# A change to a kernel

A Trainium2 kernel in raw Bass. Each change is traced through the code before it is run; then its result is given, and at the end why.

## The inputs

From the reference program:

~~~python
kernel_name = 'mk_vit_tower_d1_tok_img1024_r4_b313bd'
~~~

The reference program's inputs, by name, type and shape:

~~~text
x: float32 [16, 256, 256, 1]
L0_tok_Wa: float32 [1024, 1]
L0_tok_ba: float32 [1]
L0_tok_Wd1: float32 [3072, 3]
L0_tok_bd1: float32 [3]
L0_tok_Wd2: float32 [12288, 3]
L0_tok_bd2: float32 [3]
L0_tok_Wd3: float32 [49152, 3]
L0_tok_bd3: float32 [3]
L0_attn_Wq: float32 [16, 16, 256]
L0_attn_bq: float32 [16, 16]
L0_attn_Wk: float32 [16, 16, 256]
L0_attn_bk: float32 [16, 16]
L0_attn_Wv: float32 [16, 16, 256]
L0_attn_bv: float32 [16, 16]
L0_ffn_router_w1: float32 [256, 128]
L0_ffn_router_w2: float32 [128, 16]
L0_ffn_w1: float32 [16, 256, 512]
L0_ffn_w2: float32 [16, 256, 512]
L0_ffn_w3: float32 [16, 512, 256]
~~~

## The kernel

This version passes the check below. Parts that the changes do not touch are left out, as marked.

~~~python
import math
from contextlib import ExitStack
import concourse.bass as bass
from concourse import mybir
ALU = mybir.AluOpType
ACT = mybir.ActivationFunctionType
AX = mybir.AxisListType
F32 = mybir.dt.float32
F32R = mybir.dt.float32r
F16 = mybir.dt.float16
BF16 = mybir.dt.bfloat16
I32 = mybir.dt.int32
U32 = mybir.dt.uint32
P = 128
BIG = -3.0e38
EPS = 1e-5
class Chain:
    def __init__(self, eng, sem, per, run):
        self.eng, self.sem, self.per, self.base, self.n = eng, sem, per, run * per, 0
    def step(self, ins):
        ins.then_inc(self.sem, 1)
        self.n += 1
    def wait(self):
        self.eng.wait_ge(self.sem, self.base + self.n)
    def end(self):
        assert self.n == self.per, (self.n, self.per)
def build_program(nc, x, Wa, ba, Wd1, bd1, Wd2, bd2, Wd3, bd3, Wq, bq, Wk, bk, Wv, bv, rw1, rw2, w1, w2, w3, out):
    B, S, D, _ = x.shape
    H, HD, _ = Wq.shape
    E, _, F = w1.shape
    RH = rw1.shape[1]
    TT = S // P
    KT = D // P
    NT = B * TT
    J = H // 2
    CAP = -(-512 * 2 // E)
    IT = 4
    G = S // 8
    assert (P, KT, TT, H * HD, RH, IT * G) == (128, 2, 2, D, 128, P)
    h_dram = nc.dram_tensor("h_scratch", [B * S, D], F32, kind="Internal").ap()
    hn_dram = nc.dram_tensor("normed_scratch", [B * S, D], F32, kind="Internal").ap()
    q_dram = nc.dram_tensor("q_scratch", [2, 2, KT * P, S], F32, kind="Internal").ap()
    k_dram = nc.dram_tensor("k_scratch", [2, 2, KT * P, S], F32, kind="Internal").ap()
    with ExitStack() as ctx:
        sb = lambda n, s, d=F32: ctx.enter_context(nc.sbuf_tensor(n, s, d))
        ident = sb("ident", [P, P])
        rh = sb("router_hidden", [P, B * S])
        with ExitStack() as early:
            sbe = lambda n, s, d=F32: early.enter_context(nc.sbuf_tensor(n, s, d))
# ... lines 50 to 53 left out
        with ExitStack() as mid:
            sbm = lambda n, s, d=F32: mid.enter_context(nc.sbuf_tensor(n, s, d))
            qf = [sbm("q_hi", [P, 2, S], F32R), sbm("q_lo", [P, 2, S], F32R)]
            WT = {}
# ... lines 58 to 63 left out
            QS0, KS0 = sbm("q_stack0", [P, J, 2, S], F32R), sbm("k_stack0", [P, J, S], F32R)
            V10 = sbm("v_ones0", [P, 2, H, 3 * HD + 1], BF16)
            hacc = sbm("hacc", [P, NT, D])
            identb = sbm("identb", [P, P], BF16)
            maskS = sbm("maskS", [P, 1, P], BF16)
            maskT = sbm("maskT", [P, 1, P], BF16)
            front(nc, x, Wa, ba, [Wd1, Wd2, Wd3], [bd1, bd2, bd3], Wq, Wk, Wv, bq, bk, bv, rw1, WT, hacc, rh, q_dram, k_dram, hn_dram,
                  out, ident, identb, h_dram, maskS, maskT, (qf, kf, xT, hn1, vf, QS0, KS0, V10), rw2, (w1, w2, w3), sel, (B, S, D, H, HD, E, CAP))
        experts(nc, rh, sel, w1, w2, w3, hn_dram, out, ident, (B, S, D, E, F, CAP))
class Selection:
# ... lines 74 to 93 left out
def top_step(c, V, sel, r, i, rounds):
    k, part = divmod(i, 3)
    src = (sel.wk if k else sel.L)[r]
    new = sel.top[:, r, 8 * k:8 * k + 8]
    if part < 2:
        c.wait()
    if part == 0:
        c.step(V.max(new, src[:]))
    elif part == 1:
        if k == 0:
            c.step(V.tensor_scalar(sel.nm[:, r:r + 1], sel.top[:, r, 0:1], -1.0, None, ALU.mult))
        c.step(V.max_index(sel.ix[:, r, 8 * k:8 * k + 8], new, src[:]))
    elif k < rounds - 1:
        c.step(V.match_replace(sel.wk[r][:], new, src[:], BIG))
def top_round(c, V, sel, r, k, rounds):
    for part in range(3):
        top_step(c, V, sel, r, 3 * k + part, rounds)
def slot_rows(V, sel, r, pos, done):
    for i in range(2):
        h = slice(64 * i, 64 * i + 64)
        V.tensor_tensor(sel.idx[h, r], pos[h].rearrange("p (j i e) -> p j i e", j=4, i=2)[:, :, i], sel.base[h, r], ALU.add).then_inc(done, 1)
def slot_weights(V, sel, r, turned, done):
    for i in range(2):
        h = slice(64 * i, 64 * i + 64)
        V.tensor_copy(sel.ws[h, r], turned[h].rearrange("p (j i e) -> p j i e", j=4, i=2)[:, :, i]).then_inc(done, 1)
def top_weights(c, V, sel, r, done):
    c.step(V.reciprocal(sel.Z[:, r:r + 1], sel.Z[:, r:r + 1]))
    c.wait()
    c.step(V.tensor_scalar(sel.et[:, r], sel.et[:, r], sel.Z[:, r:r + 1], None, ALU.mult))
    c.wait()
    c.step(V.tensor_reduce(sel.tot[:, r:r + 1], sel.et[:, r:r + 1], AX.X, ALU.add))
    c.wait()
    c.step(V.tensor_scalar(sel.tot[:, r:r + 1], sel.tot[:, r:r + 1], 1e-9, None, ALU.add))
    c.wait()
    c.step(V.reciprocal(sel.tot[:, r:r + 1], sel.tot[:, r:r + 1]))
    c.wait()
    V.tensor_scalar(sel.wt[:, r], sel.et[:, r:r + 1].broadcast_to([P, 2, sel.et.shape[2]]), sel.tot[:, r:r + 1], None, ALU.mult).then_inc(done, 1)
def front(nc, x, Wa, ba, Wd, bd, Wq, Wk, Wv, bq, bk, bv, rw1, WT, hacc, rh, q_dram, k_dram, hn_dram, out, ident, identb, h_dram, maskS,
          maskT, shared, rw2, wexp, sel, dims):
    B, S, D, H, HD, E, CAP = dims
    J = H // 2
    NT = B * S // P
    NB = 12
    NG = 4
    VW = 3 * HD + 1
    RING = 4
    LN1, XT, QP, KP, VP_, EX, MT, LN2, HT, RT = -36, -21, -18, -16, -12, 22, 13, 42, 53, 58
    FIRST, LAST = LN1, 12 * (B - 1) + RT + 1
    CUT = (-18, -6)
    SYN3 = (-5, -2, 1, 4)
    IT, GR = 4, S // 8
    NTL = B // IT
    with ExitStack() as ctx:
        sb = lambda n, s, d=F32: ctx.enter_context(nc.sbuf_tensor(n, s, d))
        sem = lambda n: ctx.enter_context(nc.semaphore("a_" + n))
        ps = lambda n, s, d=F32: ctx.enter_context(nc.psum_tensor(n, s, d))
        qf, kf, xT, hn1, vf, QS0, KS0, V10 = shared
        shift = sb("log_2048", [P, 1])
        mhalf = sb("minus_half", [P, 2])
        mx = [sb(f"row_max{i}", [P, 2, H]) for i in range(2)]
        rden = [sb(f"rden{i}", [P, 8]) for i in range(2)]
        bqk = sb("bqk", [P, 2, 2])
        bvb = sb("bv_bcast", [P, D])
        rw1s = sb("rw1s", [P, 2, P])
        st = [[sb(f"stats{n}_{i}", [P, 2, 6]) for i in range(2)] for n in range(2)]
        mv = [[sb(f"mean_var{n}_{i}", [P, 2, 2]) for i in range(2)] for n in range(2)]
        ye = [[sb(f"var_eps{n}_{i}", [P, 2]) for i in range(2)] for n in range(2)]
        yp = [[sb(f"rstd_pow{n}_{i}", [P, 2]) for i in range(2)] for n in range(2)]
        yy = [[sb(f"rstd{n}_{i}", [P, 2]) for i in range(2)] for n in range(2)]
        with ExitStack() as first:
            tb = lambda n, s, d=F32: first.enter_context(nc.sbuf_tensor(n, s, d))
            X = [tb(f"x_tile{i}", [P, 8, D]) for i in range(2)]
            su_a = tb("col_sum_a", [P, 8, D // 2])
            di_a = tb("col_dif_a", [P, 8, D // 2])
            wlev = [tb(f"wband{l}", [P, 3, (8 >> l) * (D >> l) * 3]) for l in (1, 2, 3)]
            sudi = tb("col_sum_dif", [P, 2, 8, D // 2])
            su, di = sudi[:, 0], sudi[:, 1]
            junk = sudi[:].rearrange("p s r c -> p (s r c)")[:, 0:3 * 4 * D // 2].rearrange("p (b n) -> p b n", b=3)
            vs = tb("v_scaled", [P, 2, D // 4])
            wlow = tb("wlow", [P, D // 8])
            part = tb("part", [P, 10])
            bias = tb("bias", [P, 10])
            gsc = tb("gate_scale", [P, 10])
            osc = tb("out_scale", [P, 10])
            z = tb("z", [P, 10])
            ez = tb("ez", [P, 10])
            m3 = tb("m3", [P, 3])
            s4 = tb("s4", [P, 4])
            gate = tb("gate", [P, 10])
            ngate = tb("ngate", [P, 10])
            blk = tb("same_image", [P, P])
            tick = tb("tick_split", [P, 1])
            wraw = tb("wraw", [P, 3, 2, D])
            band, low, Y = [], [], []
            for i in range(2):
                band.append([tb(f"band{l}_{i}", [P, 3, 8 >> l, D >> l]) for l in (1, 2, 3)])
                low.append([tb(f"low{l}_{i}", [P, 8 >> l, D >> l]) for l in (1, 2, 3)])
                Y.append(tb(f"rec_tile{i}", [P, 8, D]))
            diag = tb("gate_diag", [P, 6, P])
        QS, KS, V1 = [QS0], [KS0], [V10]
        for i in range(1, RING):
            QS.append(sb(f"q_stack{i}", [P, J, 2, S], F32R))
            KS.append(sb(f"k_stack{i}", [P, J, S], F32R))
            V1.append(sb(f"v_ones{i}", [P, 2, H, VW], BF16))
        hn2 = sb("hn2", [P, 2, D])
        mT = [sb("negmax_hi", [H, S], F32R), sb("negmax_lo", [H, S], F32R)]
        on = sb("attn_norm", [P, 2, D])
        hn2T = sb("hn2T", [P, 2, S])
        PT0 = [[sb(f"probs_k0_{x}_{i}", [P, 4, S], F16) for x in range(2)] for i in range(3)]
        PT1 = [[sb(f"probs_k1_{x}_{i}", [P, 4, P], F16) for x in range(2)] for i in range(3)]
        pf = [sb(f"probs_full{i}", [P, 512]) for i in range(3)]
        SR = [ps(f"scores_ps{i}", [P, 512]) for i in range(2)]
        TR = [ps(f"scoresT_ps{i}", [P, 512]) for i in range(2)]
        OP = ps("out_ps", [P, 512])
        MA, MB = ps("mix_a_ps", [P, 2, 256]), ps("mix_b_ps", [P, 2, 256])
        DP = ps("vector_ps", [P, 512])
        O = OP[:, 0:8 * VW].rearrange("p (t h c) -> p t h c", t=2, c=VW)
        osum = [DP[:, 128 * i:128 * i + 128].rearrange("p (t h d) -> p t h d", t=2, d=HD) for i in range(2)]
        xh = [DP[:, 280 + 2 * n:282 + 2 * n] for n in range(2)]
        uu = [DP[:, 284 + 2 * n:286 + 2 * n] for n in range(2)]
        ww = [DP[:, 288 + 2 * n:290 + 2 * n] for n in range(2)]
        (c_in, rw1_in, filled, stack_filled, ln1_done, ln2_done, xT_ps, xT_hi, xT_lo, q_ps, k_ps, v_ps, q_hi, k_hi, q_lo, k_lo,
         v_sum, v_hi, v_rest, v_mid, v_done, q_written, k_written, s_ps, s_max, m_ps, m_hi, m_lo, m_in, st_ps, exp_done, pa_done,
         pb_done, pc_done, o_ps, o_left, o_done, h_done, h_out, hn_out, hT_ps, hT_done, rh_ps, rh_done) = (sem(n) for n in (
             "c_in", "rw1_in", "filled", "stack_filled", "ln1_done", "ln2_done", "xT_ps", "xT_hi", "xT_lo", "q_ps", "k_ps",
             "v_ps", "q_hi", "k_hi", "q_lo", "k_lo", "v_sum", "v_hi", "v_rest", "v_mid", "v_done", "q_written", "k_written", "s_ps",
             "s_max", "m_ps", "m_hi", "m_lo", "m_in", "st_ps", "exp_done", "pa_done", "pb_done", "pc_done", "o_ps", "o_left", "o_done", "h_done",
             "h_out", "hn_out", "hT_ps", "hT_done", "rh_ps", "rh_done"))
        ln = [sem("ln1_step"), sem("ln2_step")]
        pw = [sem("ln1_pow"), sem("ln2_pow")]
        stack_in = [sem(f"stack_in{i}") for i in range(RING)]
        zsum = OP
        wps = [SR[0][:].rearrange("p (k d) -> p k d", k=2), SR[1][:].rearrange("p (k d) -> p k d", k=2), MA[:]]
        x_in = [sem(f"x_in{i}") for i in range(2)]
        rec_out = [sem(f"rec_out{i}") for i in range(2)]
        (w_in, ws_in, bias_in, wqkv_in, const0, const_done, part_done, z_ready, arg_ready, exp_ready, gate_done, diag_done, low_done, syn_ps, syn_left, tiles_split, split_chain, h_in,
         tc, wt_ps, wt_hi, wt_lo) = (sem(n) for n in (
             "w_in", "small_w_in", "bias_in", "wqkv_in", "const0", "const_done", "part_done", "z_ready", "arg_ready", "exp_ready", "gate_done", "diag_done", "low_done", "syn_ps", "syn_left",
             "tiles_split", "split_chain", "h_in", "tok_chain", "wt_ps", "wt_hi", "wt_lo"))
        (rw2_in, rw2_done, base_done, hid_done, lg_ps, lists_done, ex_done, et_done, pos_ps, idx_done, w_done, w_ps, ws_done, top_chain) = (
            sem("s_" + n) for n in ("rw2_in", "rw2_done", "base_done", "hid_done", "lg_ps", "lists_done", "ex_done", "et_done", "pos_ps",
                                    "idx_done", "w_done", "w_ps", "ws_done", "top_chain"))
        (w0_hi, w0_lo) = (sem("s_w0_hi"), sem("s_w0_lo"))
        w0_in = [sem(f"s_w0_in{m}") for m in range(3)]
        rows0_in = [sem(f"s_rows0_in{j}") for j in range(4)]
        SILU, LOAD, SHIFT, RAW, LOGITS, TOP = 150, 181, 182, 186, 193, 197
        ROUNDS = CAP // 8
        LISTS = TOP + 20
        xv = x.rearrange("b (g i) w c -> (b g) (i w c)", i=8)
        hv = h_dram.rearrange("(p i) w -> p (i w)", i=8)
        block = ctx.enter_context(nc.Block())
        A, V, G = nc.scalar, nc.vector, nc.gpsimd
        ok = lambda b: 0 <= b < B
        tiles = lambda b: slice(2 * b, 2 * b + 2)
        heads_of = lambda t: t.rearrange("p t (h d) -> p t h d", d=HD)
        v_part = lambda b, x: V1[b % 4][:, :, :, x * HD:(x + 1) * HD]
        def due(t, off):
            b, r = divmod(t - off, 12)
            return (b, r) if ok(b) else (-1, -1)
        def probs(b, x, n):
            g, y = n // 3, n % 3
            r = (NG * b + g) % 3
            return PT1[r][x][:] if y == 2 else PT0[r][x][:, 2 * y:2 * y + 2, :]
        def analysis(c, eng, src, low, band, su, di):
            for l in range(3):
                R, C = 8 >> l, D >> l
                s_, d_ = su[:, 0:R, 0:C // 2], di[:, 0:R, 0:C // 2]
                pr = src[:].rearrange("p r (c two) -> p r c two", two=2)
                c.wait()
                c.step(eng.tensor_tensor(s_, pr[:, :, :, 0], pr[:, :, :, 1], ALU.add))
                if eng is nc.gpsimd:
                    c.wait()
                c.step(eng.tensor_tensor(d_, pr[:, :, :, 0], pr[:, :, :, 1], ALU.subtract))
                c.wait()
                sp_ = s_.rearrange("p (r two) c -> p r two c", two=2)
                dp_ = d_.rearrange("p (r two) c -> p r two c", two=2)
                for dst, a, op in ((low[l][:], sp_, ALU.add), (band[l][:, 0], sp_, ALU.subtract),
                                   (band[l][:, 1], dp_, ALU.add), (band[l][:, 2], dp_, ALU.subtract)):
                    if eng is nc.gpsimd:
                        c.wait()
                    c.step(eng.tensor_tensor(dst, a[:, :, 0], a[:, :, 1], op))
                src = low[l]
        @block.gpsimd
        def _(g):
            def clear(p, k):
                if k < 4:
                    G.memset(QS[p][:, 2 * k:2 * k + 2].bitcast(F32), 0.0).then_inc(stack_filled, 1)
                else:
                    G.memset(KS[p][96:P].bitcast(F32), 1.0).then_inc(stack_filled, 1)
                g.wait_ge(stack_filled, 5 * p + k + 1)
            def rstd(n, b):
                g.wait_ge(ln[n], 8 * b + 4)
                if b >= 2:
                    g.wait_ge(ln[n], 8 * (b - 2) + 8)
                G.tensor_scalar(ye[n][b % 2][:], mv[n][b % 2][:, :, 1], EPS, 1.0, ALU.add, ALU.mult).then_inc(pw[n], 1)
                g.wait_ge(pw[n], 2 * b + 1)
                G.tensor_tensor(yp[n][b % 2][:], ye[n][b % 2][:], mhalf[:], ALU.pow).then_inc(pw[n], 1)
            def probs_lo(b, n):
                N = NB * b + n
                g.wait_ge(pa_done, N + 1)
                G.tensor_tensor(probs(b, 1, n), pf[N % 3][:].rearrange("p (a q) -> p a q", a=4 if n % 3 == 2 else 2),
                                probs(b, 0, n), ALU.subtract).then_inc(pc_done if n % 3 == 2 else pb_done, 1)
            def tile(t):
                g.wait_ge(x_in[t % 2], 16 * (t // 2 + 1))
                if t >= 2:
                    g.wait_ge(syn_left, 4 * (t - 1))
                analysis(c, nc.gpsimd, X[t % 2], low[t % 2], band[t % 2], su_a, di_a)
                c.wait()
                nc.gpsimd.memset(tick[:], 0.0).then_inc(tiles_split, 1)
            def ticks(t0, t1):
                for t in range(t0, t1):
# ... lines 305 to 356 left out
                    if r == 0:
                        g.wait_ge(o_done, NG * (b + 1))
                        G.tensor_tensor(hacc[:, tiles(b), :], hacc[:, tiles(b), :], on[:], ALU.add).then_inc(h_done, 1)
            nc.gpsimd.memset(ident[:], 0.0).then_inc(const0, 1)
            nc.gpsimd.memset(maskS[:], 0.0).then_inc(const0, 1)
# ... lines 362 to 386 left out
        def _(sp):
            def written(b, x, dram, src, low, done):
                sp.wait_ge(low, 2 * (b + 1))
                if b >= 2:
                    sp.wait_ge(stack_in[(b - 2) % RING], 192 * ((b - 2) // RING + 1))
                for x in range(2):
                    sp.dma_start(dram[b % 2, x].rearrange("(f p) q -> p f q", p=P), src[x][:].bitcast(F32)).then_inc(done, 16)
            def stacked(b, dram, stack, done, parts):
                if b >= RING:
                    sp.wait_ge(st_ps, NB * (b - RING + 1))
                else:
                    sp.wait_ge(stack_filled, 5 * (b + 1))
                sp.wait_ge(done, 32 * (b + 1))
                src = dram[b % 2].rearrange("x (j a d) q -> a x d j q", a=2, d=HD)
                for a in range(2):
                    for i, x in enumerate(parts):
                        row = 48 * a + 16 * i
                        dst = stack[b % RING][row:row + HD]
                        sp.dma_start((dst[:, :, a, :] if stack is QS else dst).bitcast(F32), src[a, x]).then_inc(stack_in[b % RING], 16)
            sp.dma_start(X[0][:].rearrange("p i w -> p (i w)"), xv[0:P]).then_inc(x_in[0], 16)
            n = 0
# ... lines 408 to 425 left out
            def tile(t):
                sp.wait_ge(syn_left, 4 * (t + 1))
                sp.dma_start(hv[t * P:(t + 1) * P], Y[t % 2][:].rearrange("p i w -> p (i w)")).then_inc(rec_out[t % 2], 16)
                sp.wait_ge(rec_out[t % 2], 16 * (t // 2 + 1))
                sp.dma_start(hacc[:, 8 * t:8 * t + 8, :],
                             h_dram.rearrange("(n p) w -> p n w", p=P)[:, 8 * t:8 * t + 8, :]).then_inc(h_in, 16)
# ... lines 432 to 483 left out
        def _(pe):
            def project(m, bank, o, done):
                W = WT[m]
                n = 0
                for kt in range(2):
                    for wi, xi in ((0, 0), (0, 1), (1, 0)):
                        if m == "v":
                            lhsT, rhs = xT[xi][:, kt, o * P:(o + 1) * P], W[wi][:, kt, :]
                        else:
                            lhsT, rhs = W[wi][:, kt, o * P:(o + 1) * P], xT[xi][:, kt, :]
                        ins = pe.matmul(bank[:, o, :], lhsT, rhs, start=(n == 0), stop=(n == 5))
                        n += 1
                if o:
                    ins.then_inc(done, 1)
            def scores(b, n):
                q, k = QS[b % RING], KS[b % RING]
                if n == 0:
                    pe.wait_ge(stack_in[b % RING], 192 * (b // RING + 1))
                if n >= 2 or b:
                    pe.wait_ge(s_max, NB * b + n - 1)
                bank = SR[n % 2]
                if n < 4:
                    for x in range(4):
                        j, a = 2 * n + x // 2, x % 2
                        pe.matmul(bank[:, x * P:(x + 1) * P], q[0:96, j, a, 0:P], k[0:96, j, 0:P],
                                  start=(x == 0), stop=False, skip_group_check=True)
                    ins = pe.matmul(bank[:].rearrange("p (a k) -> p a k", a=4), identb[:], maskS[:].broadcast_to([P, 4, P]),
                                    start=False, stop=True, skip_group_check=True)
                else:
                    j = n - 4
                    for a in range(2):
                        pe.matmul(bank[:, a * S:(a + 1) * S], q[0:96, j, a, P:S], k[0:96, j, :],
                                  start=(a == 0), stop=False, skip_group_check=True)
                    ins = pe.matmul(bank[:].rearrange("p (a k) -> p a k", a=2)[:, :, P:S], identb[:], maskS[:].broadcast_to([P, 2, P]),
                                    start=False, stop=True, skip_group_check=True)
                ins.then_inc(s_ps, 1)
            def exp_scores(b, n):
                q, k = QS[b % RING], KS[b % RING]
                if n == 0:
                    pe.wait_ge(m_in, 32 * (b + 1))
                if n >= 2 or b:
                    pe.wait_ge(exp_done, NB * b + n - 1)
                bank, g, y = TR[n % 2], n // 3, n % 3
                if y < 2:
                    j = 2 * g + y
                    pe.matmul(bank[:], k[0:98, j, 0:P], q[0:98, j, :, :].rearrange("p a q -> p (a q)"),
                              start=True, stop=False, skip_group_check=True)
                    ins = pe.matmul(bank[:].rearrange("p (a q) -> p a q", a=2)[:, :, 0:P], identb[:], maskT[:].broadcast_to([P, 2, P]),
                                    start=False, stop=True, skip_group_check=True)
                else:
                    for x in range(2):
                        j = 2 * g + x
                        pe.matmul(bank[:].rearrange("p (x a q) -> p x a q", x=2, a=2)[:, x], k[0:98, j, P:S], q[0:98, j, :, P:S],
                                  start=(x == 0), stop=False, skip_group_check=True)
                    ins = pe.matmul(bank[:].rearrange("p (a k) -> p a k", a=4), identb[:], maskT[:].broadcast_to([P, 4, P]),
                                    start=False, stop=True, skip_group_check=True)
                ins.then_inc(st_ps, 1)
            def times_v(b, g, part):
                K = NG * b + g
                if g == 0 and part == 0:
                    pe.wait_ge(v_done, b + 1)
                if part == 0:
                    pe.wait_ge(pb_done, 8 * b + 2 * g + 2)
                    if K:
                        pe.wait_ge(o_left, 2 * K)
                    todo = [(0, h) for h in range(4)]
                else:
                    pe.wait_ge(pc_done, NG * b + g + 1)
                    todo = [(1, h) for h in range(4)]
                for t, h in todo:
                    n, last = 0, 2 * (t + 1) - 1
                    for kt in range(t + 1):
                        for x in range(2):
                            src = PT1[K % 3][x][:, h, :] if kt else PT0[K % 3][x][:, h, t * P:(t + 1) * P]
                            ins = pe.matmul(O[:, t, h, :], src, V1[b % 4][:, kt, 4 * g + h, :], start=(n == 0), stop=(n == last))
                            n += 1
                if part:
                    ins.then_inc(o_ps, 1)
            def tile(t):
                pe.wait_ge(part_done, t + 1)
                if t:
                    pe.wait_ge(z_ready, t)
                pe.matmul(zsum[:, 0:10], blk[:], part[:], start=True, stop=True).then_inc(arg_ready, 1)
            def synth(t, k):
                n = 4 * t + k
                if k == 0:
                    pe.wait_ge(low_done, t + 1)
                    pe.wait_ge(diag_done, 6 * (t + 1))
                if n >= 2:
                    pe.wait_ge(syn_left, n - 1)
                i, j = k // 2, k % 2
                terms = ((ident[:], low[t % 2][0][:]), (diag[:, 3 * i], band[t % 2][0][:, 0]), (diag[:, 1 + 3 * j], band[t % 2][0][:, 1]),
                         (diag[:, 2 + 3 * ((i + j) % 2)], band[t % 2][0][:, 2]))
                for m, (lhsT, src) in enumerate(terms):
                    ins = pe.matmul(TR[n % 2][:], lhsT, src.rearrange("p r c -> p (r c)"), start=(m == 0), stop=(m == 3))
                ins.then_inc(syn_ps, 1)
            def ticks(t0, t1):
                for t in range(t0, t1):
                    if 0 <= t - LOGITS < 4:
                        n = t - LOGITS
                        pe.wait_ge(hid_done, n + 1)
                        if n == 0:
                            pe.wait_ge(rw2_done, 9)
                            pe.wait_ge(s_max, NB * B)
                        for b in (2 * n, 2 * n + 1):
                            ins = pe.matmul(SR[0][:, 0:S], sel.rw2p[:, b], rh[:, b * S:(b + 1) * S], start=(b == 0), stop=(b == 7))
                        if n == 3:
                            ins.then_inc(lg_ps, 1)
                    if t == LISTS + 1:
                        pe.wait_ge(lists_done, 1)
                        pe.transpose(SR[1][:, 0:P], sel.ixf[:, 0].rearrange("p i s -> p (i s)"), ident[:]).then_inc(pos_ps, 1)
                    if 221 <= t < 224:
                        n = t - 221
                        pe.wait_ge(hid_done, 5 + n)
                        if n == 0:
                            pe.wait_ge(top_chain, 1)
                        for b in (2 * n, 2 * n + 1):
                            pe.matmul(SR[0][:, 0:S], sel.rw2p[:, b], rh[:, (8 + b) * S:(9 + b) * S], start=(b == 0), stop=False)
                    if t == 230:
                        pe.wait_ge(hid_done, 8)
                        pe.matmul(SR[0][:, 0:S], sel.rw2p[:, 6], rh[:, 14 * S:15 * S], start=False, stop=True).then_inc(lg_ps, 1)
                    if t == 232:
                        pe.wait_ge(w_done, 1)
                        pe.wait_ge(idx_done, 2)
                        pe.transpose(SR[1][:, P:2 * P], sel.wt[:, 0].rearrange("p i s -> p (i s)"), ident[:]).then_inc(w_ps, 1)
                    if t in SYN3:
                        synth(3, SYN3.index(t))
                    if t == EX:
                        pe.wait_ge(syn_left, 16)
                        pe.wait_ge(filled, 6)
                    f = t // 12
                    b, r = due(t, 0)
                    if b >= 0:
                        scores(b, r)
# ... lines 618 to 624 left out
                    if r == 0:
# ... lines 626 to 628 left out
                        if b:
                            pe.wait_ge(rh_done, b)
                        for kt in range(2):
                            ins = pe.matmul(MA[:, 0, :], rw1s[:, kt, :], hn2T[:, kt, :], start=(kt == 0), stop=(kt == 1))
                        ins.then_inc(rh_ps, 1)
                    b, r = due(t, XT)
                    if r == 0:
# ... lines 636 to 638 left out
                        for tt in range(2):
                            for kt in range(2):
                                ins = pe.transpose(MA[:, kt, tt * P:(tt + 1) * P], hn1[:, tt, kt * P:(kt + 1) * P], ident[:])
                        ins.then_inc(xT_ps, 1)
                    b, r = due(t, MT)
# ... lines 644 to 672 left out
                    if r == 0:
# ... lines 674 to 678 left out
                        for tt in range(2):
                            for kt in range(2):
                                ins = pe.transpose(MB[:, kt, tt * P:(tt + 1) * P], hn2[:, tt, kt * P:(kt + 1) * P], ident[:])
                        ins.then_inc(hT_ps, 1)
            pe.wait_ge(const_done, 4 + IT)
            pe.wait_ge(wqkv_in, 48)
            for i in range(3):
                for ft in range(2):
                    for kt in range(2):
                        ins = pe.transpose(wps[i][:, kt, ft * P:(ft + 1) * P], wraw[:, i, ft, kt * P:(kt + 1) * P], ident[:])
                ins.then_inc(wt_ps, 1)
            def synths(t):
                for k in range(3):
                    synth(t, k)
                tile(t + 1)
                synth(t, 3)
# ... lines 695 to 704 left out
        def _(act):
            def exps(b, n):
                N = NB * b + n
                act.wait_ge(st_ps, N + 1)
                if N >= 3:
                    B0, n0 = divmod(N - 3, NB)
                    if n % 3 == 2:
                        act.wait_ge(pc_done, NG * B0 + n0 // 3 + 1)
                    else:
                        act.wait_ge(pb_done, 8 * B0 + 2 * (n0 // 3) + n0 % 3 + 1)
                A.activation(pf[N % 3][:], TR[n % 2][:], ACT.Exp, bias=shift[:], scale=float(HD) ** -0.5).then_inc(exp_done, 1)
            def probs_hi(b, n):
                N = NB * b + n
                act.wait_ge(exp_done, N + 1)
                if n % 3 == 0 and N // 3 >= 3:
                    act.wait_ge(o_ps, N // 3 - 2)
                A.activation(probs(b, 0, n), pf[N % 3][:].rearrange("p (a q) -> p a q", a=4 if n % 3 == 2 else 2),
                             ACT.Copy).then_inc(pa_done, 1)
            def parts_hi(b, m, bank, full, dst, sent, done):
                act.wait_ge(full, b + 1)
                if b:
                    act.wait_ge(sent, 32 * b)
                for ft in range(2):
                    A.activation(dst[0][:, ft, :], bank[:, ft, :], ACT.Identity, bias=bqk[:, m, ft:ft + 1]).then_inc(done, 1)
            def gates(t):
                act.wait_ge(z_ready, t + 1)
                A.activation(ez[:], z[:], ACT.Exp).then_inc(exp_ready, 1)
            def diagonals(t):
                act.wait_ge(gate_done, t + 1)
                for k in range(6):
                    A.activation(diag[:, k], ident[:], ACT.Copy, scale=(gate, ngate)[k // 3][:, 7 + k % 3:8 + k % 3]).then_inc(diag_done, 1)
            def synth_left(t, k):
                act.wait_ge(syn_ps, 4 * t + k + 1)
                if t >= 2 and k == 0:
                    act.wait_ge(rec_out[t % 2], 16)
                i, j = k // 2, k % 2
                A.activation(Y[t % 2][:].rearrange("p (r i) (c j) -> p i j r c", i=2, j=2)[:, i, j],
                             TR[(4 * t + k) % 2][:].rearrange("p (r c) -> p r c", r=4), ACT.Copy).then_inc(syn_left, 1)
# ... lines 743 to 799 left out
                        if b >= 4:
                            act.wait_ge(o_ps, NG * (b - 3))
                        A.activation(v_part(b, 0), heads_of(vf), ACT.Copy).then_inc(v_hi, 1)
                    if r == 5:
                        act.wait_ge(v_rest, b + 1)
                        A.activation(v_part(b, 1), heads_of(vf), ACT.Copy).then_inc(v_mid, 1)
                    b, r = due(t, HT + 1)
                    if r == 0:
                        act.wait_ge(hT_ps, b + 1)
                        if b:
                            act.wait_ge(rh_ps, b)
                        A.activation(hn2T[:], MB[:], ACT.Copy).then_inc(hT_done, 1)
                    b, r = due(t, RT + 1)
                    if r == 0:
                        act.wait_ge(rh_ps, b + 1)
                        A.activation(rh[:, b * S:(b + 1) * S], MA[:, 0, :], ACT.Copy).then_inc(rh_done, 1)
            for i, m in enumerate("qkv"):
                act.wait_ge(wt_ps, i + 1)
                A.activation(WT[m][0][:], wps[i], ACT.Copy).then_inc(wt_hi, 1)
            def synths_left(t):
                for k in range(3):
                    synth_left(t, k)
                gates(t + 1)
                synth_left(t, 3)
                diagonals(t + 1)
            gates(0)
            diagonals(0)
            synths_left(0)
            act.wait_ge(c_in, 16 * 3)
            act.wait_ge(filled, 3)
            ticks(FIRST, CUT[0])
            synths_left(1)
            ticks(CUT[0], CUT[1])
            synths_left(2)
            ticks(CUT[1], LAST + 1)
        @block.vector
        def _(v):
            def max_scores(b, n):
                v.wait_ge(s_ps, NB * b + n + 1)
                if n == 0 and b >= 2:
                    v.wait_ge(m_ps, b - 1)
                m = mx[b % 2]
                if n < 4:
                    V.tensor_reduce(m[:, 0, 4 * n:4 * n + 4], SR[n % 2][:].rearrange("p (a k) -> p a k", a=4), AX.X,
                                    ALU.max).then_inc(s_max, 1)
                else:
                    j = n - 4
                    V.tensor_reduce(m[:, 1, 2 * j:2 * j + 2], SR[n % 2][:].rearrange("p (a k) -> p a k", a=2), AX.X,
                                    ALU.max).then_inc(s_max, 1)
            def parts_lo(b, m, bank, full, src, done):
                v.wait_ge(full, 2 * (b + 1))
                for ft in range(2):
                    V.scalar_tensor_tensor(src[1][:, ft, :], bank[:, ft, :], bqk[:, m, ft:ft + 1],
                                           src[0][:, ft, :].bitcast(F32), ALU.add, ALU.subtract).then_inc(done, 1)
            def outputs(b, g):
                K = NG * b + g
                v.wait_ge(o_ps, K + 1)
                if K >= 2:
                    v.wait_ge(o_done, K - 1)
                V.tensor_reduce(osum[K % 2], O[:, :, :, 0:3 * HD].rearrange("p t h (x d) -> p t h d x", d=HD), AX.X,
                                ALU.add).then_inc(o_left, 1)
                V.reciprocal(rden[K % 2][:].rearrange("p (t h) -> p t h", t=2), O[:, :, :, 3 * HD]).then_inc(o_left, 1)
            def normed(b, g):
                K = NG * b + g
                v.wait_ge(o_left, 2 * (K + 1))
                if g == 0 and b:
                    v.wait_ge(h_done, b)
                V.tensor_tensor(on[:, :, 64 * g:64 * g + 64].rearrange("p t (h d) -> p t h d", d=HD), osum[K % 2],
                                rden[K % 2][:].rearrange("p (t h o) -> p t h o", t=2, o=1).broadcast_to([P, 2, 4, HD]),
                                ALU.mult).then_inc(o_done, 1)
            def ln_stats(n, b):
                for tt in range(2):
                    V.bn_stats(st[n][b % 2][:, tt, :], hacc[:, tiles(b), :][:, tt, :]).then_inc(ln[n], 1)
            def ln_aggr(n, b):
                v.wait_ge(ln[n], 8 * b + 2)
                for tt in range(2):
                    V.bn_aggr(mv[n][b % 2][:, tt, :], st[n][b % 2][:, tt, :]).then_inc(ln[n], 1)
            def ln_half(n, b):
                v.wait_ge(ln[n], 8 * b + 4)
                V.tensor_scalar(xh[n], mv[n][b % 2][:, :, 1], EPS, -0.5, ALU.add, ALU.mult).then_inc(ln[n], 1)
            def ln_first(n, b):
                v.wait_ge(ln[n], 8 * b + 5)
                v.wait_ge(pw[n], 2 * b + 2)
                V.tensor_tensor(uu[n], xh[n], yp[n][b % 2][:], ALU.mult).then_inc(ln[n], 1)
            def ln_second(n, b):
                v.wait_ge(ln[n], 8 * b + 6)
                V.tensor_tensor(ww[n], uu[n], yp[n][b % 2][:], ALU.mult).then_inc(ln[n], 1)
            def ln_rstd(n, b):
                v.wait_ge(ln[n], 8 * b + 7)
                V.scalar_tensor_tensor(yy[n][b % 2][:], ww[n], 1.5, yp[n][b % 2][:], ALU.add, ALU.mult).then_inc(ln[n], 1)
            def normalise(n, b, dst, done):
                v.wait_ge(ln[n], 8 * b + 8)
                for tt in range(2):
                    ins = V.tensor_scalar(dst[:, tt, :], hacc[:, tiles(b), :][:, tt, :], mv[n][b % 2][:, tt, 0:1],
                                          yy[n][b % 2][:, tt:tt + 1], ALU.subtract, ALU.mult)
                ins.then_inc(done, 1)
            tp = Chain(v, top_chain, 0, 0)
            def tile(t):
                p = t % 2
                v.wait_ge(x_in[p], 16 * (t // 2 + 1))
                if t == 0:
                    analysis(c, V, X[0], low[0], band[0], su, di)
                    c.wait()
                else:
                    v.wait_ge(tiles_split, t)
                low_, band_ = low[p], band[p]
                if t == 0:
                    v.wait_ge(ws_in, 16 * 3 * IT)
                if t:
                    v.wait_ge(arg_ready, t)
                    v.wait_ge(low_done, t)
                c.step(V.tensor_tensor_reduce(junk[:, 0, 0:D // 8], low_[2][:, 0, :], wlow[:], 1.0, 0.0, ALU.mult, ALU.add, part[:, 0:1]))
                for l in (3, 2, 1):
                    if t == 0 and l == 1:
                        v.wait_ge(w_in, 16 * IT)
                    n = (8 >> l) * (D >> l)
                    wv_ = wlev[l - 1][:].rearrange("p c (k o) -> p o c k", o=3)
                    for o in range(3):
                        c.wait()
                        col = 1 + 3 * (3 - l) + o
                        ins = V.tensor_tensor_reduce(junk[:, :, 0:n], band_[l - 1][:].rearrange("p c r w -> p c (r w)"), wv_[:, o],
                                                     1.0, 0.0, ALU.mult, ALU.add, part[:, col:col + 1])
                        if (l, o) == (1, 2):
                            ins.then_inc(part_done, 1)
                        else:
                            c.step(ins)
                if t == 0:
# ... lines 927 to 936 left out
                z3 = z[:, 1:10].rearrange("p (l o) -> p l o", o=3)
                c.step(V.tensor_reduce(m3[:], z3, AX.X, ALU.max))
                c.step(V.tensor_scalar(z[:, 0:1], z[:, 0:1], -1.0, 88.0, ALU.mult, ALU.min))
                c.wait()
                V.tensor_tensor(z3, z3, m3[:].rearrange("p (l o) -> p l o", o=1).broadcast_to([P, 3, 3]), ALU.subtract).then_inc(z_ready, 1)
                v.wait_ge(exp_ready, t + 1)
                e3 = ez[:, 1:10].rearrange("p (l o) -> p l o", o=3)
                c.step(V.tensor_reduce(s4[:, 1:4], e3, AX.X, ALU.add))
                c.step(V.tensor_scalar(s4[:, 0:1], ez[:, 0:1], 1.0, None, ALU.add))
                c.wait()
                c.step(V.reciprocal(s4[:], s4[:]))
                if t:
                    v.wait_ge(diag_done, 6 * t)
# ... lines 950 to 959 left out
                for l in (2, 1):
                    R, C = 8 >> (l + 1), D >> (l + 1)
# ... lines 962 to 981 left out
            def ticks(t0, t1):
                for t in range(t0, t1):
# ... lines 984 to 1009 left out
                    if t in (CUT[1], 0):
                        p = 1 if t else 2
                        v.wait_ge(low_done, 4)
                        V.memset(V1[p][:, :, :, 3 * HD:VW], 1.0).then_inc(filled, 1)
                    if t == 13:
                        v.wait_ge(syn_left, 16)
                        for x in range(2):
                            v.wait_ge(rec_out[x], 32)
                        V.memset(V1[3][:, :, :, 3 * HD:VW], 1.0).then_inc(filled, 1)
                    b, r = due(t, XT + 2)
                    if r == 0:
# ... lines 1021 to 1088 left out
            for a, b_, g_, o_ in ((0, 4, 0.125, 1 / 64), (4, 7, 0.25, 1 / 16), (7, 10, 0.5, 1 / 4)):
                c.step(nc.vector.memset(gsc[:, a:b_], g_))
                c.step(nc.vector.memset(osc[:, a:b_], o_))
            V.memset(V1[0][:, :, :, 3 * HD:VW], 1.0).then_inc(filled, 1)
            V.memset(mhalf[:], -0.5).then_inc(filled, 1)
            V.memset(shift[:], math.log(2048.0)).then_inc(filled, 1)
# ... lines 1095 to 1103 left out
def experts(nc, rh, sel, w1, w2, w3, hn_dram, out, ident, dims):
    B, S, D, E, F, CAP = dims
    R = B * E // P
    IR = B // R
    KT, FT = D // P, F // P
    ST = 4
    N = ST * P
    NU = 2 * E
    SEQ = [(0, 0), (1, 0), (0, 1), (1, 1)] + [(e, c) for e in range(2, E) for c in range(2)]
    LASTU = {e: max(U for U in range(NU) if SEQ[U][0] == e) for e in range(E)}
    ROUNDS = CAP // 8
    HEAD = 3
    assert (R, IR, KT, FT, R * CAP, IR * E) == (2, 8, 2, 4, P, P)
    with ExitStack() as ctx:
        sb = lambda n, s, d=F32: ctx.enter_context(nc.sbuf_tensor(n, s, d))
        sem = lambda n: ctx.enter_context(nc.semaphore(n))
        ps = lambda n, s, d=F32: ctx.enter_context(nc.psum_tensor(n, s, d))
        sb("early_room", [P, 14112])
        raw = sel.raw
        W = [sel.W0, [[sb(f"w{m + 1}_{x}1", [P, 1024], F32R) for x in ("hi", "lo")] for m in range(3)]]
# ... lines 1124 to 1129 left out
        GP = [ps(f"gate_ps{i}", [P, N]) for i in range(2)]
        VP = [ps(f"value_ps{i}", [P, N]) for i in range(2)]
        YP = [ps(f"y_ps{i}", [P, 2, D]) for i in range(2)]
        XP = [ps(f"xT_ps{i}", [P, N]) for i in range(2)]
# ... lines 1134 to 1143 left out
        A, V, G = nc.scalar, nc.vector, nc.gpsimd
        PASSES = ((0, 0), (0, 1), (1, 0))
        rows = out.rearrange("b s d -> (b s) d")
        def splits(U):
            if U == 0:
                return [(1, m) for m in range(3)]
            if U == 3:
                return [(2, m) for m in range(3)]
            if U < 4 or U >= NU - 2:
                return []
            return [(U // 2 + 1, m) for m in ((0, 1), (2,))[U % 2]]
        def lo_count(e, m):
            return 3 * (e - 2) + m + 1
        @block.sync
        def _(sp):
            for e in range(1, E):
                for m, w in enumerate((w1, w2, w3)):
                    if e == 2:
                        sp.wait_ge(w1_lo, m + 1)
                    elif e > 2:
                        sp.wait_ge(wlo, lo_count(e - 1, m))
                    sp.dma_start(raw[m][:].rearrange("p (t c) -> p t c", c=w.shape[2]),
                                 w[e].rearrange("(t p) c -> p t c", p=P)).then_inc(raw_in[m], 16)
        @block.gpsimd
        def _(g):
            def gather(U):
                e, c = SEQ[U]
                if U >= 2:
                    g.wait_ge(xt_ps, U - 1)
                if U == 2:
                    g.wait_ge(idx_done, 2)
                for j in range(ST):
                    G.indirect_dma_start(out=xr[U % 2][:, j, :], out_offset=None, in_=hn_dram,
                                         in_offset=bass.IndirectOffsetOnAxis(ap=sel.idx[:, c, j, e:e + 1], axis=0)
                                         ).then_inc(gathered[ST * (U % 2) + j], 16)
            def scatter(U):
                e, c = SEQ[U]
                for j in range(ST):
                    g.wait_ge(ys_done, ST * U + j + 1)
                    if e:
                        g.wait_ge(scattered[ST * c + j], 16 * e)
                    G.indirect_dma_start(out=rows, out_offset=bass.IndirectOffsetOnAxis(ap=sel.idx[:, c, j, e:e + 1], axis=0),
                                         in_=ys[U % 2][:, j, :], in_offset=None, compute_op=ALU.add
                                         ).then_inc(scattered[ST * c + j], 16)
# ... lines 1188 to 1198 left out
        def _(pe):
            def turn(U):
                if U:
                    pe.wait_ge(xh_done, KT * U)
                    pe.wait_ge(xl_done, KT * U)
                if U == 2:
                    pe.wait_ge(ws_done, 2)
                for j in range(ST):
                    if U:
                        pe.wait_ge(gathered[ST * (U % 2) + j], 16 * ((U + 1) // 2))
                    for kt in range(KT):
                        ins = pe.transpose(XP[kt][:, j * P:(j + 1) * P], xr[U % 2][:, j, kt * P:(kt + 1) * P], ident[:])
                ins.then_inc(xt_ps, 1)
            def unit(U):
# ... lines 1213 to 1216 left out
                for ft in range(FT):
                    for m, bank, used, full in ((0, GP, silu_done, g_ps), (1, VP, hf_done, v_ps)):
                        if U or ft >= 2:
                            pe.wait_ge(used, FT * U + ft - 1)
                        if ft == 0 and c == 0 and e:
                            pe.wait_ge(w1_lo if e == 1 else wlo, m + 1 if e == 1 else lo_count(e, m))
                        n = 0
                        for kt in range(KT):
                            for wi, xi in PASSES:
                                ins = pe.matmul(bank[ft % 2][:], w[m][wi][:, kt * F + ft * P:kt * F + (ft + 1) * P],
                                                xg[U % 2][xi][:, kt, :], start=(n == 0), stop=(n == 5))
                                n += 1
                        ins.then_inc(full, 1)
# ... lines 1230 to 1258 left out
        def _(act):
            def weight_hi(e, m):
                act.wait_ge(raw_in[m], 16 * e)
                if e >= 2:
                    act.wait_ge(y_ps, 2 * (LASTU[e - 2] + 1))
                A.activation(W[e % 2][m][0][:], raw[m][:], ACT.Copy).then_inc(whi, 1)
            def x_hi(U, kt):
                if kt == 0:
                    act.wait_ge(xt_ps, U + 1)
                A.activation(xg[U % 2][0][:, kt, :], XP[kt][:], ACT.Copy).then_inc(xh_done, 1)
            def hidden_hi(U, ft):
                act.wait_ge(hf_done, FT * U + ft + 1)
                A.activation(hp[0][:, ft, :], hf[ft % 2][:], ACT.Copy).then_inc(hh_done, 1)
            def weighted(U, st):
                e, c = SEQ[U]
                if st % 2 == 0:
                    act.wait_ge(y_ps, 2 * U + st // 2 + 1)
                if U >= 2:
                    act.wait_ge(scattered[ST * SEQ[U - 2][1] + st], 16 * (SEQ[U - 2][0] + 1))
                A.activation(ys[U % 2][:, st, :], YP[st // 2][:, st % 2, :], ACT.Copy, scale=sel.ws[:, c, st, e:e + 1]).then_inc(ys_done, 1)
# ... lines 1279 to 1294 left out
            A.activation(rh[:, 15 * S:16 * S], rh[:, 15 * S:16 * S], ACT.Silu).then_inc(hid_done, 1)
            for kt in range(KT):
                x_hi(0, kt)
            for U in range(NU):
                unit(U)
# ... lines 1300 to 1306 left out
        def _(v):
            c1 = Chain(v, chain, 0, 0)
            def weight_lo(e, m):
                v.wait_ge(whi, 3 * (e - 1) + m + 1)
                V.tensor_tensor(W[e % 2][m][1][:], raw[m][:], W[e % 2][m][0][:].bitcast(F32), ALU.subtract).then_inc(wlo, 1)
            def x_lo(U, kt):
                v.wait_ge(xh_done, KT * U + kt + 1)
                V.tensor_tensor(xg[U % 2][1][:, kt, :], XP[kt][:], xg[U % 2][0][:, kt, :].bitcast(F32), ALU.subtract).then_inc(xl_done, 1)
            def hidden_lo(U, ft):
                v.wait_ge(hh_done, FT * U + ft + 1)
                V.tensor_tensor(hp[1][:, ft, :], hf[ft % 2][:], hp[0][:, ft, :].bitcast(F32), ALU.subtract).then_inc(hl_done, 1)
            def unit(U):
# ... lines 1319 to 1347 left out
                for en, m in splits(U):
                    if en > 1:
                        weight_lo(en, m)
            for kt in range(KT):
                x_lo(0, kt)
            v.wait_ge(lg_ps, 1)
            c1.step(V.tensor_tensor(sel.L[1][:], sel.L[1][:], YP[0][:, 0, :], ALU.add))
# ... lines 1355 to 1358 left out
_INS = ["x", "L0_tok_Wa", "L0_tok_ba", "L0_tok_Wd1", "L0_tok_bd1", "L0_tok_Wd2", "L0_tok_bd2", "L0_tok_Wd3", "L0_tok_bd3",
        "L0_attn_Wq", "L0_attn_bq", "L0_attn_Wk", "L0_attn_bk", "L0_attn_Wv", "L0_attn_bv", "L0_ffn_router_w1",
        "L0_ffn_router_w2", "L0_ffn_w1", "L0_ffn_w2", "L0_ffn_w3"]
def kernel(**inputs):
# ... lines 1363 to 1367 left out
    for name in _INS:
        a = _np.ascontiguousarray(inputs[name])
        arrays[f"in_{name}"] = a
        args.append(nc.dram_tensor(f"in_{name}", a.shape, mybir.dt.from_np(a.dtype), kind="ExternalInput").ap())
    shape = inputs["x"].shape[:3]
    args.append(nc.dram_tensor("out_0", shape, F32, kind="ExternalOutput").ap())
# ... lines 1374 to 1377 left out
~~~

## The check

Each version is built for the chip and then run in the instruction-level simulator with its race detector on. The run must end, and the outputs must be finite and agree with the reference within bounds. A version can fail by a data race, a semaphore race, a deadlock, NaN or inf, wrong values, a read of memory that it has not written, or a refusal by the build. The simulator fills memory that was never written with NaN and refuses most reads of bytes that still belong to an earlier tile. The race detector takes semaphore waits and drains, with what follows from them, as order. Queue order serves between TensorE's matmuls and transposes, except in the row-tile case below; on another engine it does not order a compute instruction's write after an earlier compute instruction's read, whatever the distance. It also counts as data races, when nothing orders them, two engines on one PSUM bank and 32-partition quadrant, reads included; two matmuls from different row tiles of one tiling mode into one bank and quadrant; and two Pool instructions in which different Q7 cores both read or both write the same 16 partitions, the cores being counted from each operand's start partition. A wait on an engine's compute instruction covers its earlier compute instructions. Most reads of SBUF or PSUM bytes last written under another tensor's name are refused, padding included.

## Change 1, to the kernel above

~~~diff
--- before.py
+++ after.py
@@ -207,11 +207,10 @@
         OP = ps("out_ps", [P, 512])
         MA, MB = ps("mix_a_ps", [P, 2, 256]), ps("mix_b_ps", [P, 2, 256])
         DP = ps("vector_ps", [P, 512])
-        O = OP[:, 0:8 * VW].rearrange("p (t h c) -> p t h c", t=2, c=VW)
-        osum = [DP[:, 128 * i:128 * i + 128].rearrange("p (t h d) -> p t h d", t=2, d=HD) for i in range(2)]
-        xh = [DP[:, 280 + 2 * n:282 + 2 * n] for n in range(2)]
-        uu = [DP[:, 284 + 2 * n:286 + 2 * n] for n in range(2)]
-        ww = [DP[:, 288 + 2 * n:290 + 2 * n] for n in range(2)]
+        O = [bank[:, 0:8 * VW].rearrange("p (t h c) -> p t h c", t=2, c=VW) for bank in (OP, DP)]
+        osum = [sb(f"out_sum{i}", [P, 2, 4, HD]) for i in range(2)]
+        small = sb("newton", [P, 12])
+        xh, uu, ww = ([small[:, 4 * i + 2 * n:4 * i + 2 * n + 2] for n in range(2)] for i in range(3))
         (c_in, rw1_in, filled, stack_filled, ln1_done, ln2_done, xT_ps, xT_hi, xT_lo, q_ps, k_ps, v_ps, q_hi, k_hi, q_lo, k_lo,
          v_sum, v_hi, v_rest, v_mid, v_done, q_written, k_written, s_ps, s_max, m_ps, m_hi, m_lo, m_in, st_ps, exp_done, pa_done,
          pb_done, pc_done, o_ps, o_left, o_done, h_done, h_out, hn_out, hT_ps, hT_done, rh_ps, rh_done) = (sem(n) for n in (
@@ -544,8 +543,8 @@
                     pe.wait_ge(v_done, b + 1)
                 if part == 0:
                     pe.wait_ge(pb_done, 8 * b + 2 * g + 2)
-                    if K:
-                        pe.wait_ge(o_left, 2 * K)
+                    if K >= 2:
+                        pe.wait_ge(o_left, 2 * (K - 1))
                     todo = [(0, h) for h in range(4)]
                 else:
                     pe.wait_ge(pc_done, NG * b + g + 1)
@@ -555,7 +554,7 @@
                     for kt in range(t + 1):
                         for x in range(2):
                             src = PT1[K % 3][x][:, h, :] if kt else PT0[K % 3][x][:, h, t * P:(t + 1) * P]
-                            ins = pe.matmul(O[:, t, h, :], src, V1[b % 4][:, kt, 4 * g + h, :], start=(n == 0), stop=(n == last))
+                            ins = pe.matmul(O[K % 2][:, t, h, :], src, V1[b % 4][:, kt, 4 * g + h, :], start=(n == 0), stop=(n == last))
                             n += 1
                 if part:
                     ins.then_inc(o_ps, 1)
@@ -856,15 +855,15 @@
                 v.wait_ge(o_ps, K + 1)
                 if K >= 2:
                     v.wait_ge(o_done, K - 1)
-                V.tensor_reduce(osum[K % 2], O[:, :, :, 0:3 * HD].rearrange("p t h (x d) -> p t h d x", d=HD), AX.X,
+                V.tensor_reduce(osum[K % 2][:], O[K % 2][:, :, :, 0:3 * HD].rearrange("p t h (x d) -> p t h d x", d=HD), AX.X,
                                 ALU.add).then_inc(o_left, 1)
-                V.reciprocal(rden[K % 2][:].rearrange("p (t h) -> p t h", t=2), O[:, :, :, 3 * HD]).then_inc(o_left, 1)
+                V.reciprocal(rden[K % 2][:].rearrange("p (t h) -> p t h", t=2), O[K % 2][:, :, :, 3 * HD]).then_inc(o_left, 1)
             def normed(b, g):
                 K = NG * b + g
                 v.wait_ge(o_left, 2 * (K + 1))
                 if g == 0 and b:
                     v.wait_ge(h_done, b)
-                V.tensor_tensor(on[:, :, 64 * g:64 * g + 64].rearrange("p t (h d) -> p t h d", d=HD), osum[K % 2],
+                V.tensor_tensor(on[:, :, 64 * g:64 * g + 64].rearrange("p t (h d) -> p t h d", d=HD), osum[K % 2][:],
                                 rden[K % 2][:].rearrange("p (t h o) -> p t h o", t=2, o=1).broadcast_to([P, 2, 4, HD]),
                                 ALU.mult).then_inc(o_done, 1)
             def ln_stats(n, b):
~~~

### Trace

1. The hunks in order.
- Allocation hunk: `O` becomes a list of two views, one over `OP` (out_ps) and one over `DP` (vector_ps). `osum` leaves PSUM for the SBUF tensors `out_sum0` and `out_sum1`. `xh`, `uu` and `ww` leave PSUM for slices of a new SBUF tensor `newton` of shape [P, 12].
- `times_v`, wait: `if K: o_left >= 2*K` becomes `if K >= 2: o_left >= 2*(K-1)`.
- `times_v`, matmul: the target becomes `O[K % 2]`.
- `outputs`: the reads become `O[K % 2]`, and the reduce writes `osum[K % 2][:]`.
- `normed`: it reads `osum[K % 2][:]`.

2. Shapes and indices of the new names.
- HD is 16, since `row = 48 * a + 16 * i` stacks parts of HD rows. So VW = 3*16+1 = 49 and 8*VW = 392 fp32 columns, or 1568 bytes, inside a 2 KiB bank. Each `O` view is [P, 2, 4, 49].
- `out_sum` is [P, 2, 4, 16], the same shape as the old 128-column view.
- The generator gives i=0: xh = columns 0:2 and 2:4; i=1: uu = 4:6 and 6:8; i=2: ww = 8:10 and 10:12. These six slices are disjoint and fill exactly 12 columns. Unpacking three lists into three names matches.
- `xh[n]` is still an AP, so `ln_half`, `ln_first`, `ln_second` and `ln_rstd` need no edit. The two printed uses of `osum` gained `[:]`, as tensor handles need.

3. Does matmul group K overwrite a bank that is still being read?
- Each group adds two to `o_left`, once from the reduce and once from the reciprocal.
- K=0 writes OP with no wait. K=1 writes DP with no wait. K=2 writes OP and waits for `o_left >= 2`, which means both reads of group 0. K=3 waits for 4, both reads of group 1 from DP.
- Middle trip K=30: the wait is 58 = 2*29, so groups 0 to 28 are read, and group 28 was the last user of OP. Last trip K=63: the wait is 124, groups 0 to 61, and 61 used DP.
- The lag of two matches `K % 2`. The line `pe.wait_ge(o_left, 2 * (K - 1))` closes it.

4. Can TensorE and VectorE meet in one bank?
- While `outputs` reads group K, TensorE may write K+1, which is in the other bank. Group K+2 is held by step 3.
- `outputs` for K waits for `o_ps >= K+1`. `o_ps` is attached to the last part-1 matmul of group K, and the Trainium skill (TensorE page) says matmuls complete in program order, so part 0 is covered as well.
- The printed VectorE writes to DP were `osum`, `xh`, `uu` and `ww`, and all of them now go to SBUF. Any use of DP in the omitted parts of `ticks` cannot be seen.

5. First use of each bank. OP also carries `zsum`, which is written by `tile(t)` on PE and read when z is formed.
- Before the K=0 matmul, PE has waited at t == EX for `syn_left >= 16`. The synths of tile 3 need `diag_done`, which needs `gate_done`, which comes after the z read of tile 3. So OP is quiet.
- K=1 now writes DP with no wait. Nothing printed writes or reads DP before that, since the early LN1 work, from tick -36, uses `newton`.

6. Accumulation bits. Each (t, h) group runs from `start=(n == 0)` to `stop=(n == last)` before the next begins, so a later start clears only the bits of finished sums. The PSUM page says data is left alone by that clear. A new group in the other bank has its own zero region. The columns read, 0 to 48 of each (t, h), are all written by a start matmul before `o_ps`.

7. Do other buffers depend on the stronger wait that was removed?
- `PT0`/`PT1[K % 3]`: `probs_hi` at group 3 waits for `o_ps >= 1`, the end of group 0. That rests on `o_ps` and not on `o_left`.
- `probs_lo` writes the lo half of the same slot after `pa_done`, which follows that wait.
- `V1[b % 4]`: the fill for b=4 waits for `o_ps >= 4`, the end of image 0.
- Neither changes, although PE may now run one group further ahead of VectorE. No printed line uses PE progress as proof that `outputs` ran.

8. `out_sum` and `rden` between trips.
- `outputs` for K=2 waits for `o_done >= 1`, so `normed` of group 0 has read `out_sum0` and `rden0`. K=63 waits for 62, which is group 61.
- `normed` waits for `o_left >= 2*(K+1)`, so both writes of K have landed. Both waits are explicit, so the same-engine hazard that the VectorE page warns of is covered.

9. `newton` has one copy per n. Could image b+1 overwrite xh too early?
- `ln_half(n, 1)` waits for `ln >= 12`, and the read of xh by `ln_first(n, 0)` gave count 6.
- uu: `ln_first(n, 1)` waits for 13, and the read by `ln_second(n, 0)` gave 7. ww: the write waits for 14, and its read gave 8.
- Each read follows its write by a wait (5, 6, 7). The n=0 and n=1 columns are disjoint.

10. Operand legality. The reduce reads one PSUM input and writes fp32 to SBUF. `normed`, `ln_first`, `ln_second` and `ln_rstd` now take two SBUF inputs, all starting at partition 0, so the start-quadrant condition on the VectorE page is not met. GpSimd touches `ye` and `yp` only, never `newton`.

11. SBUF space. The growth is 2*512 + 48 = 1072 bytes per partition.
- The new tensors are allocated after `pf`, outside the closed `first` stack. The tensors from `q_stack1` to `pf` take 83136 + 8192 + 24576 = 115904 bytes. The `first` tensors come to about 105600 bytes from the same base.
- So `newton`, live from the early LN1 work, does not lie on `X`, `band` or `Y`. That closes the aliasing question.
- For the total: `ident` and `rh` 16896, front's small tensors 2748, the `mid` tensors about 89920 if the omitted lines give `WT` six tiles and `kf`, `xT`, `hn1` and `vf` full sizes, and 115904. This makes 225468, and with the growth 226540, against 229376 active bytes.
- The SBUF page's roughly 208 KiB usable would be exceeded before the change under these guesses, so either the guessed sizes or the applied limit differ. Lines 58 to 63 are left out, so the true margin cannot be formed. It remains a risk of a build refusal.

12. Deadlock. The PE wait is weaker than before and VectorE's order is unchanged. K=2 needs group 0's reads, which need only `o_ps >= 1`. No cycle appears.

13. Weighing. No fault is certain. The riskiest new access is the TensorE write of odd groups into DP, which `o_left >= 2*(K-1)` closes against the reads of two groups earlier. What remains is SBUF room for 1 KiB and unseen uses of DP. The forecast is that the version passes.

Verdict before the run: it passes the check (chance of passing: 77 in 100).

### Result

The version passed the check. It also gave the right result on a Trainium2 chip.

## Why change 1 passed

A near version failed with a data race:

~~~text
PsumBankConflict: PSUM bank conflict (core 0): PE WRITE(vector_ps) and the earlier DVE WRITE(vector_ps) both use PSUM bank 7, partitions 0-31, and nothing orders them: the earlier instruction is DVE instruction #332 and engine PE is only synchronized with DVE instructions through #331.
Prior Instruction I-7999 : DVE TensorTensor wait:S[a_ln1_pow]>=12 out=[dt.float32@vector_ps_set+484:[[512, 128], [1, 2]]] in=[dt.float32@vector_ps_set+480:[[512, 128], [1, 2]], dt.float32@rstd_pow0_1_set:[[2, 128], [1, 2]]] op=AluOpType.mult  update:S[a_ln1_step]++1
[cut]
~~~

From that version to this one:

~~~diff
--- before.py
+++ after.py
@@ -210,7 +210,6 @@
         O = [bank[:, 0:8 * VW].rearrange("p (t h c) -> p t h c", t=2, c=VW) for bank in (OP, DP)]
         osum = [sb(f"out_sum{i}", [P, 2, 4, HD]) for i in range(2)]
-        xh = [DP[:, 480 + 2 * n:482 + 2 * n] for n in range(2)]
-        uu = [DP[:, 484 + 2 * n:486 + 2 * n] for n in range(2)]
-        ww = [DP[:, 488 + 2 * n:490 + 2 * n] for n in range(2)]
+        small = sb("newton", [P, 12])
+        xh, uu, ww = ([small[:, 4 * i + 2 * n:4 * i + 2 * n + 2] for n in range(2)] for i in range(3))
         (c_in, rw1_in, filled, stack_filled, ln1_done, ln2_done, xT_ps, xT_hi, xT_lo, q_ps, k_ps, v_ps, q_hi, k_hi, q_lo, k_lo,
          v_sum, v_hi, v_rest, v_mid, v_done, q_written, k_written, s_ps, s_max, m_ps, m_hi, m_lo, m_in, st_ps, exp_done, pa_done,
~~~

The change lets TensorE write `vector_ps`, because odd groups now go to `O[1]`, a view of `DP`. In the passing kernel only VectorE is seen using that bank, so its small scratch could sit there.

The easiest break was to leave that scratch in `DP`. The near version did so, with `uu = [DP[:, 484 + 2 * n:486 + 2 * n] ...]`. Its message shows the TensorTensor of `ln_first`, writing `vector_ps_set+484`. Its wait `S[a_ln1_pow]>=12` fits `2 * b + 2` with b = 5. A PE write to the same bank, likely the K = 1 group near tick EX, has no order against it.

Columns 480 to 491 lie beyond the 392 that `O` uses. The check's rule goes by bank and 32-partition quadrant, so disjoint columns do not help; the Trainium skill's PSUM page says the same of the hardware. On a chip the near version was not run.

Here `small = sb("newton", [P, 12])` and the three lists cut from it take the layer-norm scratch out of PSUM, and `out_sum` holds the sums. What VectorE still reads in `DP` is held by `pe.wait_ge(o_left, 2 * (K - 1))` against TensorE's next write there, and by `v.wait_ge(o_ps, K + 1)` before the read.

The trace in hindsight. No step that the verdict rests on is false. Step 10's aside that GpSimd touches `ye` and `yp` only is too narrow: `rstd` also reads `mv` and `mhalf`, though never `newton`. Step 4 decided it: the printed VectorE writes to `DP` "now go to SBUF". Step 3 closes the reuse, recounted: K = 2 waits for 2, K = 30 for 58, K = 63 for 124, each covering group K - 2. Step 9 holds too: waits 12, 13 and 14 exceed counts 6, 7 and 8. Step 11 recounts to 115904 and about 105600 bytes, so `newton` and `out_sum` lie above the `first` tensors. Its total of 226540 rested on guessed sizes for left-out lines; the build's acceptance settles the room. Step 4's doubt about unseen uses of `DP` is settled as far as the check goes: no bank conflict was reported. Step 5 also leaned on left-out gate lines.

To carry over. When a matmul target is given a second PSUM bank, list every other engine's small scratch in that bank, disjoint columns included. Each must move out or be ordered against the new TensorE writes, since the conflict goes by bank and quadrant.
